# Start-up weight loads split and reordered; context split, query-input transposes and second score half moved within the attention steps

A Trainium2 kernel in raw Bass, reviewed for correctness before it was run.

## The reference

~~~python
import numpy as np
import jax
import jax.numpy as jnp
def _softmax(x, axis=-1):
    return jax.nn.softmax(x, axis=axis)
def _gelu(x):
    return jax.nn.gelu(x, approximate=True)
def _silu(x):
    return jax.nn.silu(x)
def _sigmoid(x):
    return jax.nn.sigmoid(x)
def _layernorm(x, axis=-1, eps=1e-05):
    m = jnp.mean(x, axis=axis, keepdims=True)
    v = jnp.var(x, axis=axis, keepdims=True)
    return (x - m) / jnp.sqrt(v + eps)
def _scatter_add(tgt, idx, src, axis=0):
    return tgt.at[idx].add(src)
def _segment_sum(src, seg, n):
    return jax.ops.segment_sum(src, seg, n)
kernel_name = 'mk_flamingo_gated_d1_seqx_r4_62d3a2'
def setup_inputs(seed: int=0):
    np.random.seed(seed)
    _w = jnp.asarray
    def _rec_inputs():
        import jax
        import jax.numpy as jnp
        _rk = jax.random.key(seed)
        x = -0.0003929 + 0.9999 * jax.random.normal(jax.random.fold_in(_rk, 1), (32, 100, 512), jnp.float32)
        _lenS = 100 - jax.random.randint(jax.random.fold_in(_rk, 7), (32,), 0, max(1, 100 // 4) + 1, jnp.int32)
        _lenS2 = 361 - jax.random.randint(jax.random.fold_in(_rk, 8), (32,), 0, max(1, 361 // 4) + 1, jnp.int32)
        _ctx_1024P = jax.random.normal(jax.random.fold_in(_rk, 11), (32, 16, 256), jnp.float32)
        _ctx_1024c = jax.random.dirichlet(jax.random.fold_in(_rk, 511), 0.3 * jnp.ones((16,), jnp.float32), (32, 361))
        _ctx_1024t = jnp.einsum('bsk,bkd->bsd', _ctx_1024c, _ctx_1024P)
        _ctx_1024t = _ctx_1024t * jax.lax.rsqrt(jnp.mean(jnp.square(_ctx_1024t)) + 1e-12) * 0.953939
        ctx_1024 = 0.000227908 + 0.99994 * (_ctx_1024t + 0.3 * jax.random.normal(jax.random.fold_in(_rk, 611), (32, 361, 256), jnp.float32))
        _g = jax.random.normal(jax.random.fold_in(_rk, 9001), (2, 1), jnp.float32)
        _g = jnp.sign(_g) * jnp.maximum(jnp.abs(_g), 1.0) + (_g == 0) * 1.0
        g_xattn = _g[0]
        g_ffn = _g[1]
        return (x, ctx_1024, g_xattn, g_ffn)
    x, ctx_1024, g_xattn, g_ffn = _rec_inputs()
    def _L0_xattn_setup():
        import jax, jax.numpy as jnp
        import numpy as np
        EPS = 1e-05
        def rmsnorm(x, g, eps=EPS):
            var = jnp.mean(jnp.square(x), axis=-1, keepdims=True)
            return x * jax.lax.rsqrt(var + eps) * g
        key = jax.random.key(seed)
        ks = jax.random.split(key, 8)
        B, Sq, Skv = (2, 1024, 128)
        dim, cdim, H, D = (512, 256, 16, 128)
        inner = H * D
        s = lambda f: 1.0 / np.sqrt(f)
        return {'hidden_states': jax.random.normal(ks[0], (B, Sq, dim), jnp.float32), 'encoder_hidden_states': jax.random.normal(ks[1], (B, Skv, cdim), jnp.float32), 'Wq': jax.random.normal(ks[2], (dim, inner), jnp.float32) * s(dim), 'Wk': jax.random.normal(ks[3], (cdim, inner), jnp.float32) * s(cdim), 'Wv': jax.random.normal(ks[4], (cdim, inner), jnp.float32) * s(cdim), 'Wo': jax.random.normal(ks[5], (inner, dim), jnp.float32) * s(inner), 'gq': jnp.ones((D,), jnp.float32), 'gk': jnp.ones((D,), jnp.float32)}
    _L0_xattn_all = _L0_xattn_setup()
    _L0_xattn_in = {k: v for k, v in _L0_xattn_all.items() if k in ('Wq', 'Wk', 'Wv', 'Wo', 'gq', 'gk')}
    del _L0_xattn_all
    def _L0_ffn_setup():
        import jax, jax.numpy as jnp
        import numpy as np
        SWIGLU_ALPHA = 1.702
        SWIGLU_LIMIT = 7.0
        B, S, H, E, K, I = (2, 512, 512, 32, 4, 256)
        key = jax.random.key(seed)
        ks = jax.random.split(key, 8)
        return {'hidden_states': jax.random.normal(ks[0], (B, S, H), jnp.float32), 'gate_w': jax.random.normal(ks[1], (E, H), jnp.float32) * 0.02, 'gate_b': jnp.zeros((E,), jnp.float32), 'w_gate': jax.random.normal(ks[2], (E, H, I), jnp.float32) * 0.02, 'b_gate': jnp.zeros((E, I), jnp.float32), 'w_up': jax.random.normal(ks[3], (E, H, I), jnp.float32) * 0.02, 'b_up': jnp.zeros((E, I), jnp.float32), 'w_down': jax.random.normal(ks[4], (E, I, H), jnp.float32) * 0.02, 'b_down': jnp.zeros((E, H), jnp.float32)}
    _L0_ffn_all = _L0_ffn_setup()
    _L0_ffn_in = {k: v for k, v in _L0_ffn_all.items() if k in ('gate_w', 'gate_b', 'w_gate', 'b_gate', 'w_up', 'b_up', 'w_down', 'b_down')}
    del _L0_ffn_all
    return {'x': x, 'ctx_1024': ctx_1024, 'g_xattn': g_xattn, 'g_ffn': g_ffn, 'L0_xattn_Wq': _L0_xattn_in['Wq'], 'L0_xattn_Wk': _L0_xattn_in['Wk'], 'L0_xattn_Wv': _L0_xattn_in['Wv'], 'L0_xattn_Wo': _L0_xattn_in['Wo'], 'L0_xattn_gq': _L0_xattn_in['gq'], 'L0_xattn_gk': _L0_xattn_in['gk'], 'L0_ffn_gate_w': _L0_ffn_in['gate_w'], 'L0_ffn_gate_b': _L0_ffn_in['gate_b'], 'L0_ffn_w_gate': _L0_ffn_in['w_gate'], 'L0_ffn_b_gate': _L0_ffn_in['b_gate'], 'L0_ffn_w_up': _L0_ffn_in['w_up'], 'L0_ffn_b_up': _L0_ffn_in['b_up'], 'L0_ffn_w_down': _L0_ffn_in['w_down'], 'L0_ffn_b_down': _L0_ffn_in['b_down']}
def reference(x, ctx_1024, g_xattn, g_ffn, L0_xattn_Wq, L0_xattn_Wk, L0_xattn_Wv, L0_xattn_Wo, L0_xattn_gq, L0_xattn_gk, L0_ffn_gate_w, L0_ffn_gate_b, L0_ffn_w_gate, L0_ffn_b_gate, L0_ffn_w_up, L0_ffn_b_up, L0_ffn_w_down, L0_ffn_b_down):
    import jax
    import jax.numpy as jnp
    def _L0_xattn_ref(hidden_states, encoder_hidden_states, Wq, Wk, Wv, Wo, gq, gk):
        import jax, jax.numpy as jnp
        import numpy as np
        EPS = 1e-05
        def rmsnorm(x, g, eps=EPS):
            var = jnp.mean(jnp.square(x), axis=-1, keepdims=True)
            return x * jax.lax.rsqrt(var + eps) * g
        B, Sq, _ = hidden_states.shape
        Skv = encoder_hidden_states.shape[1]
        D = gq.shape[0]
        H = Wq.shape[1] // D
        scale = 1.0 / np.sqrt(D)
        q = (hidden_states @ Wq).reshape(B, Sq, H, D)
        k = (encoder_hidden_states @ Wk).reshape(B, Skv, H, D)
        v = (encoder_hidden_states @ Wv).reshape(B, Skv, H, D)
        q = rmsnorm(q, gq)
        k = rmsnorm(k, gk)
        scores = jnp.einsum('bqhd,bkhd->bhqk', q, k) * scale
        attn = jax.nn.softmax(scores, axis=-1)
        out = jnp.einsum('bhqk,bkhd->bqhd', attn, v)
        out = out.reshape(B, Sq, H * D)
        return out @ Wo
    def _L0_ffn_ref(hidden_states, gate_w, gate_b, w_gate, b_gate, w_up, b_up, w_down, b_down):
        import jax, jax.numpy as jnp
        import numpy as np
        SWIGLU_ALPHA = 1.702
        SWIGLU_LIMIT = 7.0
        B, S, H, E, K, I = (2, 512, 512, 32, 4, 256)
        Bb, Ss, Hh = hidden_states.shape
        x = hidden_states.reshape(-1, Hh)
        logits = x @ gate_w.T + gate_b
        topk_logits, topk_idx = jax.lax.top_k(logits, K)
        topk_weight = jax.nn.softmax(topk_logits.astype(jnp.float32), axis=-1)
        flat_idx = topk_idx.reshape(-1)
        xs = jnp.repeat(x, K, axis=0)
        order = jnp.argsort(flat_idx)
        xt = xs[order]
        gid = flat_idx[order]
        group_sizes = jnp.bincount(flat_idx, length=E).astype(jnp.int32)
        gate = jax.lax.ragged_dot(xt, w_gate, group_sizes) + b_gate[gid]
        up = jax.lax.ragged_dot(xt, w_up, group_sizes) + b_up[gid]
        gate = jnp.minimum(gate, SWIGLU_LIMIT)
        up = jnp.clip(up, -SWIGLU_LIMIT, SWIGLU_LIMIT)
        glu = gate * jax.nn.sigmoid(SWIGLU_ALPHA * gate)
        activated = (up + 1.0) * glu
        outs = jax.lax.ragged_dot(activated, w_down, group_sizes) + b_down[gid]
        inv = jnp.argsort(order)
        outs = outs[inv].reshape(-1, K, Hh)
        y = jnp.sum(outs * topk_weight[..., None], axis=1).astype(x.dtype)
        return y.reshape(Bb, Ss, Hh)
    x = x + jnp.tanh(g_xattn[0]) * _L0_xattn_ref(_layernorm(x, axis=-1), ctx_1024, L0_xattn_Wq, L0_xattn_Wk, L0_xattn_Wv, L0_xattn_Wo, L0_xattn_gq, L0_xattn_gk)
    x = x + jnp.tanh(g_ffn[0]) * _L0_ffn_ref(_layernorm(x, axis=-1), L0_ffn_gate_w, L0_ffn_gate_b, L0_ffn_w_gate, L0_ffn_b_gate, L0_ffn_w_up, L0_ffn_b_up, L0_ffn_w_down, L0_ffn_b_down)
    return x
_drawn_inputs = setup_inputs
def setup_inputs(seed=0):
    import zlib
    import numpy as np
    out = dict(_drawn_inputs(seed))
    spreads = {'L0_xattn_gq': (1.0, 0.2),
     'L0_xattn_gk': (1.0, 0.561),
     'L0_ffn_gate_b': (0.0, 0.273),
     'L0_ffn_b_gate': (0.0, 0.8),
     'L0_ffn_b_up': (0.0, 0.8),
     'L0_ffn_b_down': (0.0, 0.1)}
    factors = {'L0_ffn_w_up': 3.275}
    for name, (base, spread) in spreads.items():
        noise = np.random.default_rng([zlib.crc32(name.encode()), seed]).standard_normal(out[name].shape)
        drawn = base * np.exp(spread * noise) if base else spread * noise
        out[name] = jnp.asarray(drawn.astype(out[name].dtype))
    for name, factor in factors.items():
        out[name] = (out[name] * factor).astype(out[name].dtype)
    return out
~~~

## The kernel before

This version passed the check below.

Parts that the change does not touch are left out, as marked.

~~~python
from contextlib import ExitStack
import concourse.bass as bass
from concourse import mybir
from concourse.bass import ds
fp32 = mybir.dt.float32
f32r = mybir.dt.float32r
bf16 = mybir.dt.bfloat16
i32 = mybir.dt.int32
u32 = mybir.dt.uint32
ALU = mybir.AluOpType
ACT = mybir.ActivationFunctionType
X = mybir.AxisListType.X
class Uses:
    def __init__(self, per_pair, pairs):
        self.per_pair, self.pairs, self.count, self.pair = per_pair, pairs, 0, None
    def take(self):
        self.count += 1
        return self.count
    def at(self, use):
        return use if self.pair is None else use + (self.pair - 1) * self.per_pair
    def enter_loop(self, pair):
        self.pair, self.entered = pair, self.count
# ... lines 23 to 26 left out
def wait_for(eng, sem, value):
    if not isinstance(value, int) or value > 0:
        eng.wait_ge(sem, value)
def flamingo_block(nc, x, ctx, g_xattn, g_ffn, wq, wk, wv, wo, gq, gk,
                   gate_w, gate_b, w_gate, b_gate, w_up, b_up, w_down, b_down, out):
    B, SQ, DM = x.shape
    SK, DC = ctx.shape[1:]
    D = gq.shape[0]
    H = wq.shape[1] // D
    E, _, F = w_gate.shape
    TOPK = 4
    EPS = 1e-5
    PAIRS = B // 2
    GH = 4
    NG = H // GH
    UNITS = 2 * NG
    MC, CC = DM // 128, DC // 128
    KT = -(-SK // 128)
    KROWS = [min(128, SK - 128 * t) for t in range(KT)]
    ctxstack = ExitStack()
    with ctxstack as outer:
        def sem(name):
            return outer.enter_context(nc.semaphore(name))
        def keep(name, shape, dt=fp32):
            return outer.enter_context(nc.sbuf_tensor(name, shape, dt))
        bias_dram = nc.dram_tensor("bias_parts", (E, 3, 2 * F + DM), bf16, kind="Internal").ap()
        xn2_dram = nc.dram_tensor("xn2_rows", (B * SQ, DM), fp32, kind="Internal").ap()
# ... lines 54 to 63 left out
        def sb(name, shape, dt=fp32):
            return attn.enter_context(nc.sbuf_tensor(name, shape, dt))
        wq_sb = sb("wq_sb", [128, MC, H * D])
        whole = ExitStack()
        wk_whole = whole.enter_context(nc.sbuf_tensor("wk_whole", [128, CC, H * D], fp32))
        ctx_whole = whole.enter_context(nc.sbuf_tensor("ctx_whole", [128, 2, KT, DC], fp32))
        pT_whole = whole.enter_context(nc.sbuf_tensor("pT_whole", [128, KT, GH * SQ], fp32))
# ... lines 71 to 117 left out
        NT = -(-(B * SQ * TOPK + E * 127) // 128)
        XB = 4
        NT += -NT % XB
        NB = 4
        EW = MC * 2 * F + (F // 128) * DM
        FC = F // 128
        moe = ExitStack()
        def sm(name, shape, dt=fp32):
            return moe.enter_context(nc.sbuf_tensor(name, shape, dt))
# ... lines 127 to 137 left out
        def sr(name, shape, dt=fp32):
            return routing.enter_context(nc.sbuf_tensor(name, shape, dt))
# ... lines 140 to 168 left out
        shift = sr("shift", [SQ, E])
        place = sr("place", [SQ, B, E])
        wide = sr("wide", [SQ, max(TOPK * B, NT) * E])
        hot_place = wide[:, 0:TOPK * B * E].rearrange("p (k b e) -> p k b e", k=TOPK, b=B)
# ... lines 173 to 179 left out
        NH = 3
# ... lines 181 to 189 left out
        def st(name, shape, dt=fp32):
            return tiles.enter_context(nc.sbuf_tensor(name, shape, dt))
# ... lines 192 to 202 left out
        def ps(name, shape):
            return outer.enter_context(nc.psum_tensor(name, shape, fp32))
# ... lines 205 to 207 left out
        ps_act1 = ps("ps_act1", [128, 512])
        ps_dve = ps("ps_dve", [128, 512])
        act_bank = [ps_act0, ps_act1]
        HOT_SUM_STEP = 2 + TOPK + TOPK - 1
        ps_rank = ps_k[0:SQ, 0:2, :].rearrange("p a c -> p (a c)")[:, 0:B * E]
        ps_count = ps_s[0:SQ, :, :].rearrange("p a c -> p (a c)")[:, 0:B * E]
        ps_map = ps_dve
        ps_xT, ps_hT, ps_gu, ps_o = ps_act0, ps_act1, ps_s, [ps_dve, ps_k[:, 0, :]]
        ctx_loaded = [sem(f"ctx_loaded{r}") for r in range(2)]
        x_loaded = [sem(f"x_loaded{r}") for r in range(2)]
        xres_loaded = [sem(f"xres_loaded{r}") for r in range(2)]
        wk_loaded, wq_loaded, wv_loaded, wo_loaded = (sem(f"w{c}_loaded") for c in "kqvo")
        wk_split = sem("wk_split")
        ctxT_rounded = sem("ctxT_rounded")
        ctx_split = sem("ctx_split")
        pT_rounded = sem("pT_rounded")
        pT_split = sem("pT_split")
        small_loaded = sem("small_loaded")
        gatew_loaded = sem("gatew_loaded")
        consts_ready = sem("consts_ready")
        scalars_ready = sem("scalars_ready")
        ctx_free = sem("ctx_free")
        k_full = sem("k_full")
        ksq_ready = sem("ksq_ready")
        kss_ready = sem("kss_ready")
        kse_ready = sem("kse_ready")
        rk_ready = sem("rk_ready")
        kn_ready = sem("kn_ready")
        act_full = sem("act_full")
        act_drained = sem("act_drained")
        dve_full = sem("dve_full")
        dve_drained = sem("dve_drained")
        qse_ready = sem("qse_ready")
        rq_ready = sem("rq_ready")
        s_full = sem("s_full")
# ... lines 243 to 291 left out
        ACT_USES = UNITS * (GH + KT + CC) + 2 * NG
        DVE_USES = UNITS + 2 * 3 + NG + 2 * CC + 2
        class Span:
            def __init__(self, place, pair, prev, cur, nxt):
                self.place, self.pair, self.prev, self.cur, self.nxt = place, pair, prev, cur, nxt
            def unit(self, k):
                return self.prev if k < 0 else self.cur
            def batch(self, r):
                return self.prev if r < 0 else (self.cur if r < 2 else self.nxt)
        parts = [(slice(0, 128), slice(0, KT - 1)), (slice(0, KROWS[-1]), slice(KT - 1, KT))]
        probs_use = {}
        def run(eng, steps, uses=()):
# ... lines 304 to 314 left out
            for l in range(NG + 2):
                steps(Span("after", PAIRS, True, False, False), l)
        def rows(dram, batch):
            return dram[ds(batch, 1), :, :].rearrange("o s d -> (o s) d")
        def ctx_rows_in(eng, batch, slot):
            full = SK // 128
            src = rows(ctx, batch)
            eng.dma_start(ctx_whole[:, slot, 0:full, :],
                          src[0:full * 128, :].rearrange("(t p) c -> p t c", p=128)).then_inc(ctx_loaded[slot], 16)
# ... lines 324 to 327 left out
                eng.wait_ge(xn2_stored[r], 16 * PAIRS)
        block = outer.enter_context(nc.Block())
        def expert_tiles(eng, stage):
            stage(0, 0, (True, False, True))
            for j in range(1, XB):
                stage(j, j, (True, True, True))
            with eng.Fori(1, NT // XB - 1) as q:
                for i in range(XB):
                    stage(XB * q + i, i, (True, True, True))
            for i in range(XB):
                stage(NT - XB + i, i, (True, True, i < XB - 1))
            stage(NT, 0, (False, True, False))
        @block.sync
        def _(sp):
            ctx_rows_in(sp, 0, 0)
            for r in range(2):
                sp.dma_start(x_in[:, r, :], rows(x, r)).then_inc(x_loaded[r], 16)
            sp.dma_start(wq_sb[:], wq.rearrange("(c p) n -> p c n", p=128)).then_inc(wq_loaded, 16)
            sp.dma_start(wk_whole[:], wk.rearrange("(c p) n -> p c n", p=128)).then_inc(wk_loaded, 16)
            sp.dma_start(wv_sb[:], wv.rearrange("(c p) n -> p c n", p=128)).then_inc(wv_loaded, 16)
            sp.dma_start(wo_sb[:], wo.rearrange("(h p) n -> p h n", p=128)).then_inc(wo_loaded, 16)
            def residual_rows_in(p, r):
                wait_for(sp, x1_stored[r], 16 * p)
                wait_for(sp, xn2_stored[r], 16 * p)
                sp.dma_start(x1[:, r, :], rows(x, 2 * p + r)).then_inc(xres_loaded[r], 16)
            def steps(s, l):
                p = s.pair
                if l == 1:
                    if s.cur:
                        residual_rows_in(p, 0)
                    if s.nxt:
                        sp.wait_ge(qse_ready, NG * p + 1)
                        for r in range(2):
                            sp.dma_start(x_in[:, r, :], rows(x, 2 * p + 2 + r)).then_inc(x_loaded[r], 16)
                if l == 5 and s.cur:
                    residual_rows_in(p, 1)
                if l == 2 and s.cur:
                    wait_for(sp, ctx_free, 2 * p)
                    ctx_rows_in(sp, 2 * p + 1, 1)
                if l == 6 and s.nxt:
                    wait_for(sp, ctx_free, 2 * p + 1)
                    ctx_rows_in(sp, 2 * p + 2, 0)
                for at, rel in ((3, -1), (7, 0)):
                    if l == at and s.batch(rel):
                        sp.wait_ge(bn_ready[1], 2 * p + rel + 1)
                        sp.dma_start(rows(out, 2 * p + rel), x1[:, rel % 2, :]).then_inc(x1_stored[rel % 2], 16)
                for at, rel in ((4, -1), (0, -2)):
                    if l == at and s.batch(rel):
                        sp.wait_ge(xn2_ready, 2 * p + rel + 1)
                        sp.dma_start(xn2_dram[ds((2 * p + rel) * SQ, SQ), :], xn2[:, rel % 2, :])\
# ... lines 378 to 409 left out
        def _(pool):
            pool.dma_start(gq_col[:], gq.rearrange("(p o) -> p o", o=1)).then_inc(small_loaded, 16)
            pool.dma_start(gk_col[:], gk.rearrange("(p o) -> p o", o=1)).then_inc(small_loaded, 16)
            pool.dma_start(gx_row[:, 0:1], g_xattn.partition_broadcast(128)).then_inc(small_loaded, 16)
            pool.dma_start(gx_row[:, 1:2], g_ffn.partition_broadcast(128)).then_inc(small_loaded, 16)
            pool.dma_start(gate_bias[:], gate_b.partition_broadcast(SQ)).then_inc(small_loaded, 16)
            pool.dma_start(gwn_sb, gate_w).then_inc(gatew_loaded, 16)
            pool.memset(ident[:], 0.0).then_inc(consts_ready, 1)
            pool.memset(minus_half[:], -0.5).then_inc(consts_ready, 1)
# ... lines 419 to 423 left out
            pool.affine_select(out=ident[:], in_=ident[:], compare_op=ALU.not_equal, fill=1.0, base=0,
                               pattern=[[-1, 128]], channel_multiplier=1).then_inc(consts_ready, 1)
            def norm_root(kind, batch, r):
                pool.wait_ge(mv_ready[kind], batch + 1)
                pool.sem_inc(pool_turns, 1)
                pool.tensor_scalar(ln_var[:, kind, r, :], ln_mv[:, kind, r, 1:2], EPS, None, ALU.add)\
                    .then_inc(var_ready[kind], 1)
                pool.wait_ge(var_ready[kind], batch + 1)
                pool.tensor_tensor(ln_rstd[:, kind, r, :], ln_var[:, kind, r, :], minus_half[0:SQ, 0:1], ALU.pow)\
                    .then_inc(rstd_ready[kind], 1)
            def query_root(n, g):
                pool.wait_ge(qse_ready, n)
                pool.tensor_tensor(rq[:, g, :, :].rearrange("p h r -> p (h r)"), q_se[:],
                                   minus_half[0:SQ, 0:2 * GH], ALU.pow).then_inc(rq_ready, 1)
            def split_ctx(slot, batch):
                pool.wait_ge(ctxT_rounded, CC * (batch + 1))
                pool.sem_inc(pool_turns, 1)
                for rows_, ts in parts:
                    pool.tensor_copy(ctx_hi[rows_, slot, ts, :], ctx_whole[rows_, slot, ts, :]).then_inc(ctx_split, 1)
                pool.wait_ge(ctx_split, 4 * batch + 2)
                pool.sem_inc(pool_turns, 1)
                for rows_, ts in parts:
                    pool.tensor_tensor(ctx_lo[rows_, slot, ts, :], ctx_whole[rows_, slot, ts, :],
                                       ctx_hi[rows_, slot, ts, :].bitcast(fp32), ALU.subtract).then_inc(ctx_split, 1)
            for r in range(2):
                norm_root(0, r, r)
            query_root(1, 0)
            def steps(s, l):
                p = s.pair
                n = UNITS * p + l
                def normalise_probs(hp, u):
                    pool.wait_ge(exp_done, GH * u + 2 * hp + 2)
                    pool.tensor_tensor(p_inv[:, 2 * hp:2 * hp + 2], p_sum[:, 2 * hp:2 * hp + 2],
                                       minus_one[0:SQ, 0:2], ALU.pow).then_inc(pinv_ready, 1)
                    pool.wait_ge(pinv_ready, 2 * u + hp + 1)
                    pr = probs[:, 2 * hp:2 * hp + 2, :]
                    pool.tensor_tensor(pr, pr, p_inv[:, 2 * hp:2 * hp + 2].unsqueeze(2)
                                       .broadcast_to([SQ, 2, SK]), ALU.mult).then_inc(probs_ready, 1)
                if s.unit(l - 2):
                    normalise_probs(1, n - 2)
                for at, rel in ((1, 0), (5, 1)):
                    if l == at and s.cur:
                        split_ctx(rel, 2 * p + rel)
                if s.cur:
                    pool.wait_ge(kss_ready, n + 1)
                    pool.sem_inc(pool_turns, 1)
                    pool.tensor_scalar(k_se[:], k_ss[:], D * EPS, None, ALU.add).then_inc(kse_ready, 1)
                    pool.wait_ge(kse_ready, n + 1)
                    pool.tensor_tensor(rk[:].rearrange("p t h -> p (t h)"), k_se[:].rearrange("p t h -> p (t h)"),
                                       minus_half[:, 0:KT * GH], ALU.pow).then_inc(rk_ready, 1)
                if l == 7 and s.nxt:
                    query_root(NG * p + 5, 0)
                if l in (0, 1, 2) and s.cur:
                    query_root(NG * p + l + 2, l + 1)
                for at, r in ((2, 0), (3, 1)):
                    if l == at and s.nxt:
                        norm_root(0, 2 * p + 2 + r, r)
                if s.unit(l - 1):
                    normalise_probs(0, n - 1)
                for at, rel in ((3, -1), (7, 0)):
                    if l == at and s.batch(rel):
                        norm_root(1, 2 * p + rel, rel % 2)
            run(pool, steps)
            pool.wait_ge(top_ready, 2 * B)
            attention_stored(pool)
            pool.iota(iota_e_i[:], pattern=[[1, E]], base=0, channel_multiplier=0).then_inc(moe_consts, 1)
            pool.iota(iota_l_i[:], pattern=[[1, 128]], base=0, channel_multiplier=0).then_inc(moe_consts, 1)
            pool.iota(iota_t_i[:], pattern=[[1, NT]], base=0, channel_multiplier=0).then_inc(moe_consts, 1)
            pool.iota(token_i[:], pattern=[[SQ, B]], base=1, channel_multiplier=1).then_inc(moe_consts, 1)
            pool.memset(before[:], 1.0).then_inc(moe_consts, 1)
            pool.memset(ones_sq[:], 1.0).then_inc(moe_consts, 1)
            pool.memset(ones_eb[:], 1.0).then_inc(moe_consts, 1)
            pool.memset(ones3[:], 1.0).then_inc(moe_consts, 1)
            pool.wait_ge(moe_consts, 8)
            pool.affine_select(out=before[:], in_=before[:], compare_op=ALU.is_gt, fill=0.0, base=0,
                               pattern=[[1, SQ]], channel_multiplier=-1).then_inc(moe_consts, 1)
            pool.wait_ge(bias_loaded, 48)
            pool.tensor_copy(b_part[:, 0, :], b_nat[:]).then_inc(bias_step, 1)
            pool.wait_ge(bias_step, 1)
            pool.tensor_tensor(b_rest[:, 0, :], b_nat[:], b_part[:, 0, :], ALU.subtract).then_inc(bias_step, 1)
# ... lines 504 to 528 left out
            AHEAD = 5
# ... lines 530 to 544 left out
        def _(act):
            act.wait_ge(small_loaded, 16 * 5)
            act.activation(tanh_x[:], gx_row[:, 0:1], ACT.Tanh).then_inc(scalars_ready, 1)
            act.activation(tanh_f[:], gx_row[:, 1:2], ACT.Tanh).then_inc(scalars_ready, 1)
# ... lines 549 to 568 left out
            def steps(s, l):
                p = s.pair
                n = UNITS * p + l
                def drain_probs(t):
                    drain(pT_whole[0:KROWS[t], t, :], lambda bank: bank[0:KROWS[t], 0:GH * SQ], GH * SQ)
                def drain_keys(h):
                    drain(kT[:, h, :], lambda bank: bank[:, 0:SK], SK)
                def drain_mix(c):
                    drain(mixT[:, c, :], lambda bank: bank[:, 0:GH * SQ], GH * SQ)
                def exponentials(hp, lag):
                    u, g, r = n - lag, (l - lag) % NG, (l - lag) % UNITS // NG
# ... lines 580 to 590 left out
                if s.unit(l - 1):
                    for h in range(GH // 2, GH):
                        drain_keys(h)
                if s.cur:
                    act.wait_ge(k_full, n + 1)
                    act.activation(kn[:].rearrange("p t h d -> p (t h d)"),
# ... lines 597 to 600 left out
                if s.unit(l - 2):
                    for t in range(KT):
                        drain_probs(t)
                    probs_use[s.place, l] = uses.count
                if s.unit(l - 1):
                    exponentials(0, 1)
                if (l in (6, 7) and s.nxt) or (l in (0, 1) and s.cur):
                    for t in range(2):
                        drain_queries({6: 0, 7: 1, 0: 2, 1: 3}[l], t)
# ... lines 610 to 646 left out
        def _(dve):
            dve.wait_ge(small_loaded, 16 * 5)
            dve.tensor_scalar(gqk[:], gq_col[:], gk_col[:, 0:1], None, ALU.mult).then_inc(scalars_ready, 1)
            dve.wait_ge(scalars_ready, 3)
# ... lines 651 to 653 left out
            def next_full():
                u = uses.take()
                dve.wait_ge(dve_full, uses.at(u))
            def norm_stats(kind, batch, r, src):
                dve.bn_stats(ln_stats[:, kind, r, :], src).then_inc(bn_ready[kind], 1)
                dve.wait_ge(bn_ready[kind], batch + 1)
                dve.sem_inc(dve_turns, 1)
                dve.bn_aggr(ln_mv[:, kind, r, :], ln_stats[:, kind, r, :]).then_inc(mv_ready[kind], 1)
            def normalise(kind, batch, r, dst, src, done):
                dve.wait_ge(rstd_ready[kind], batch + 1)
                dve.tensor_scalar(dst, src, ln_mv[:, kind, r, 0:1], ln_rstd[:, kind, r, 0:1],
                                  ALU.subtract, ALU.mult).then_inc(done, 1)
            def drain_ctxT(slot, batch):
                for c in range(CC):
                    next_full()
                    dve.tensor_copy(ctxT_hi[:, slot, c, 0:SK], ps_dve[:, 0:SK]).then_inc(ctxT_rounded, 1)
                    dve.wait_ge(ctxT_rounded, CC * batch + c + 1)
                    dve.tensor_tensor(ctxT_lo[:, slot, c, 0:SK], ps_dve[:, 0:SK],
                                      ctxT_hi[:, slot, c, 0:SK].bitcast(fp32), ALU.subtract).then_inc(dve_drained, 1)
            def drain_xT(r):
                next_full()
                dve.tensor_copy(xT[:, :, r, :], ps_dve[:, 0:MC * SQ].rearrange("p (c q) -> p c q", c=MC))\
# ... lines 676 to 685 left out
            for r in range(2):
                dve.wait_ge(x_loaded[r], 16)
                norm_stats(0, r, r, x_in[:, r, :])
                normalise(0, r, r, x_in[:, r, :], x_in[:, r, :], xn_ready)
            for r in range(2):
                drain_xT(r)
            dve.wait_ge(wk_loaded, 16)
            dve.tensor_copy(wk_hi[:], wk_whole[:]).then_inc(wk_split, 1)
            dve.wait_ge(wk_split, 1)
            dve.tensor_tensor(wk_lo[:], wk_whole[:], wk_hi[:].bitcast(fp32), ALU.subtract).then_inc(wk_split, 1)
            drain_query_sums(0)
            def steps(s, l):
                p = s.pair
                n = UNITS * p + l
                def maxima(hp):
                    u, g, r = n - 1, (l - 1) % NG, (l - 1) % UNITS // NG
                    dve.wait_ge(s_full, 2 * u + hp + 1)
                    dve.tensor_reduce(s_max[:, hp, :], ps_s[0:SQ, :, 0:SK], X, ALU.max).then_inc(smax_ready, 1)
                    dve.wait_ge(smax_ready, 2 * u + hp + 1)
                    dve.scalar_tensor_tensor(s_bias[:, hp, :], s_max[:, hp, :], -1.0,
                                             rq[:, g, 2 * hp:2 * hp + 2, r], ALU.mult, ALU.mult)\
                       .then_inc(sbias_ready, 1)
                if (l == 7 and s.nxt) or (l in (0, 1, 2) and s.cur):
                    drain_query_sums(NG * p + (l + 1) % UNITS if l < 7 else NG * (p + 1))
                for at, rel in ((4, -1), (0, -2)):
                    if l == at and s.batch(rel):
                        next_full()
                        dve.tensor_copy(xn2T[:].rearrange("p c q -> p (c q)"), ps_dve[:, 0:MC * SQ])\
                           .then_inc(dve_drained, 1)
                for at, rel in ((1, -2), (5, -1)):
                    if l == at and s.batch(rel):
                        b, r = 2 * p + rel, rel % 2
                        next_full()
                        dve.tensor_tensor(logits[:, r, :], ps_dve[0:SQ, 0:E], gate_bias[:], ALU.add)\
                           .then_inc(dve_drained, 1)
                        dve.wait_ge(dve_drained, uses.at(uses.count))
                        dve.sem_inc(dve_turns, 1)
                        dve.max(best[:], logits[:, r, :]).then_inc(best_ready, 1)
                        dve.wait_ge(best_ready, 2 * b + 1)
                        dve.sem_inc(dve_turns, 1)
                        dve.max_index(best_index[:], best[:], logits[:, r, :]).then_inc(best_ready, 1)
                        dve.tensor_copy(top_value[:, ds(b, 1), :].rearrange("p o k -> p (o k)"), best[:, 0:TOPK])\
                           .then_inc(top_ready, 1)
                        dve.wait_ge(best_ready, 2 * b + 2)
                        dve.tensor_copy(top_index[:, ds(b, 1), :].rearrange("p o k -> p (o k)"), best_index[:, 0:TOPK])\
                           .then_inc(top_ready, 1)
                for at, r in ((4, 0), (5, 1)):
                    if l == at and s.nxt:
                        drain_xT(r)
                if (l == 3 and s.cur) or (l == 7 and s.nxt):
                    drain_ctxT((l // NG + 1) % 2, 2 * p + (l + 1) // NG)
                if s.cur:
                    dve.wait_ge(ksq_ready, n + 1)
                    dve.tensor_reduce(k_ss[:], kn[:], X, ALU.add).then_inc(kss_ready, 1)
                if s.unit(l - 1):
                    dve.wait_ge(rq_ready, (NG * p + (l - 1) % NG + 1) if l > 0 else NG * p)
                    maxima(0)
                for at, r in ((2, 0), (3, 1)):
                    if l == at and s.nxt:
                        dve.wait_ge(x_loaded[r], 16 * (p + 2))
                        norm_stats(0, 2 * p + 2 + r, r, x_in[:, r, :])
                if s.cur:
                    dve.wait_ge(rk_ready, n + 1)
                    dve.tensor_tensor(kn[:].rearrange("p t h d -> p (t h) d"),
                                      ps_k[:].rearrange("p t (h d) -> p (t h) d", h=GH),
                                      rk[:].rearrange("p t h -> p (t h)").unsqueeze(2)
                                      .broadcast_to([128, KT * GH, D]), ALU.mult).then_inc(kn_ready, 1)
                for at, r in ((2, 0), (3, 1)):
                    if l == at and s.nxt:
                        normalise(0, 2 * p + 2 + r, r, x_in[:, r, :], x_in[:, r, :], xn_ready)
                if s.unit(l - 2):
                    use = probs_use[s.place, l]
                    dve.wait_ge(act_drained, use + (p - 1) * ACT_USES if s.place == "loop" else use)
                    for rows_, ts in parts:
                        dve.tensor_copy(pT_hi[rows_, ts, :], pT_whole[rows_, ts, :]).then_inc(pT_rounded, 1)
                for at, rel in ((3, -1), (7, 0)):
                    if l == at and s.batch(rel):
                        b, r = 2 * p + rel, rel % 2
                        next_full()
# ... lines 765 to 781 left out
                for at, rel in ((3, -1), (7, 0)):
                    if l == at and s.batch(rel):
                        r = rel % 2
                        normalise(1, 2 * p + rel, r, xn2[:, r, :], x1[:, r, :], xn2_ready)
# ... lines 786 to 827 left out
            then(dve.tensor_tensor(count[:], count[:], shift[:].unsqueeze(2).broadcast_to([SQ, E, B]), ALU.add))
            then(dve.tensor_tensor(place[:], ps_rank.rearrange("p (b e) -> p b e", b=B),
                                   count[:].rearrange("p e b -> p b e"), ALU.add))
            for k in range(TOPK):
                then(dve.tensor_tensor(hot_place[:, k, :, :], hot[:, k, :, :], place[:], ALU.mult))
            then(dve.tensor_reduce(slot_f[:], hot_place, X, ALU.add))
            then(dve.tensor_copy(slot_i[:], slot_f[:]))
# ... lines 835 to 860 left out
            def stage(j, i, has):
                r = i % 2
                if not has[0]:
                    return
                dve.wait_ge(gu_full, j + 1)
# ... lines 866 to 876 left out
        def _(pe):
# ... lines 878 to 889 left out
            def transpose_ctx(slot, batch_of_slot, c):
# ... lines 891 to 896 left out
                last.then_inc(dve_full, 1)
            def transpose_x(r, batch):
                pe.wait_ge(xn_ready, batch + 1)
                bank = dve_use()
                for c in range(MC):
                    last = transpose(bank[:, SQ * c:SQ * c + SQ], x_in[:, r, 128 * c:128 * c + 128], SQ)
                last.then_inc(dve_full, 1)
            def queries(g):
                for t in range(2):
                    bank = act_use()
                    for j in range(2):
                        h = GH * g + 2 * t + j
                        for c in range(MC):
                            last = mm(bank[:, 2 * SQ * j:2 * SQ * (j + 1)], wq_sb[:, c, D * h:D * h + D],
                                      xT[:, c, :, :].rearrange("p r q -> p (r q)"), start=(c == 0), stop=(c == MC - 1))
                    last.then_inc(act_full, 1)
# ... lines 913 to 915 left out
                for h in range(GH):
                    for r in range(2):
                        last = mm(bank[0:SQ, 2 * h + r:2 * h + r + 1], q_sq[:, h, SQ * r:SQ * r + SQ], ones_col[:],
                                  start=True, stop=True)
                last.then_inc(dve_full, 1)
            query_uses = []
            pe.wait_ge(consts_ready, 7)
            pe.wait_ge(gatew_loaded, 16)
            bank = dve_use()
            for c in range(MC):
                last = transpose(bank[:, E * c:E * c + E], gwn_sb[:, 128 * c:128 * c + 128], E)
            last.then_inc(dve_full, 1)
            for c in range(CC):
                transpose_ctx(0, 0, c)
            for r in range(2):
                transpose_x(r, r)
            pe.wait_ge(dve_drained, dves.count)
            pe.wait_ge(wq_loaded, 16)
            queries(0)
            query_uses.append(acts.count)
            query_sums()
            queries(1)
            query_uses.append(acts.count)
            pe.wait_ge(wk_split, 2)
            pe.wait_ge(wv_loaded, 16)
            pe.wait_ge(wo_loaded, 16)
            def steps(s, l):
                p = s.pair
                n = UNITS * p + l
                new, mid, late, old = s.cur, s.unit(l - 1), s.unit(l - 2), s.unit(l - 3)
                mid_g, mid_slot = (l - 1) % NG, (l - 1) % UNITS // NG
                old_g, old_slot = (l - 3) % NG, (l - 3) % UNITS // NG
                kT_uses, mix_uses = [], []
                def raw_keys(t, c):
                    slot, g = l // NG, l % NG
                    for rows_part, weights_part in ((ctxT_hi, wk_lo), (ctxT_hi, wk_hi), (ctxT_lo, wk_hi)):
                        last = mm(ps_k[:, t, :], rows_part[:, slot, c, 128 * t:128 * t + 128],
                                  weights_part[:, c, GH * D * g:GH * D * (g + 1)],
                                  start=(c == 0 and weights_part is wk_lo),
                                  stop=(c == CC - 1 and rows_part is ctxT_lo))
                    if t == KT - 1 and c == CC - 1:
                        last.then_inc(k_full, 1)
                def transpose_xn2(rel):
                    r = rel % 2
                    pe.wait_ge(xn2_ready, 2 * p + rel + 1)
                    bank = dve_use()
                    for c in range(MC):
                        last = transpose(bank[:, SQ * c:SQ * c + SQ], xn2[:, r, 128 * c:128 * c + 128], SQ)
                    last.then_inc(dve_full, 1)
                def gate_logits():
                    bank = dve_use()
                    for c in range(MC):
                        last = mm(bank[0:SQ, 0:E], xn2T[:, c, :], gwT[:, c, :], start=(c == 0), stop=(c == MC - 1))
                    last.then_inc(dve_full, 1)
                def short_uses():
                    if (l == 7 and s.nxt) or (l in (0, 1, 2) and s.cur):
                        yield query_sums
                    for at, rel in ((4, -1), (0, -2)):
                        if l == at and s.batch(rel):
                            yield lambda: transpose_xn2(rel)
                    for at, rel in ((1, -2), (5, -1)):
                        if l == at and s.batch(rel):
                            yield gate_logits
                    for at, r in ((4, 0), (5, 1)):
                        if l == at and s.nxt:
                            yield lambda: transpose_x(r, 2 * p + 2 + r)
                    if (l == 3 and s.cur) or (l == 7 and s.nxt):
                        slot = (l // NG + 1) % 2
                        for c in range(CC):
                            yield lambda: transpose_ctx(slot, p if slot else p + 1, c)
                        ctx_use[0] = dves.count
                def transpose_probs(t):
                    bank = act_use()
                    for h in range(GH):
                        last = transpose(bank[0:KROWS[t], SQ * h:SQ * h + SQ],
                                         probs[:, h, 128 * t:128 * t + KROWS[t]], SQ)
                        if t == 0 and h == 0 and old and old_g == NG - 1:
                            last.then_inc(ctx_free, 1)
                    last.then_inc(act_full, 1)
                def transpose_keys(h):
                    bank = act_use()
                    for t in range(KT):
                        last = transpose(bank[:, 128 * t:128 * t + KROWS[t]], kn[0:KROWS[t], t, h, :],
                                         KROWS[t])
                    last.then_inc(act_full, 1)
                    kT_uses.append(acts.count)
                def scores(hp):
                    u = n - 1
                    pe.wait_ge(act_drained, acts.at(kT_uses[2 * hp + 1]))
# ... lines 1005 to 1025 left out
                for i in range(KT * CC):
                    if new:
                        raw_keys(i // CC, i % CC)
                    if mid and i < GH:
                        if i == 0:
                            pe.wait_ge(kn_ready, n)
                        transpose_keys(i)
                    if i % 2 == 1:
                        next(short, lambda: None)()
                for use in short:
                    use()
# ... lines 1037 to 1041 left out
                if late:
                    pe.wait_ge(probs_ready, 2 * (n - 2) + 2)
                    transpose_probs(0)
                if mid:
                    scores(0)
                if late:
                    for t in range(1, KT):
                        transpose_probs(t)
                for at, rel in ((3, -1), (7, 0)):
                    if l == at and s.batch(rel):
                        bank = dve_use()
                        for h in range(H):
                            last = mm(bank[0:SQ, :], oT[:, h, :], wo_sb[:, h, :], start=(h == 0), stop=(h == H - 1))
                        last.then_inc(dve_full, 1)
                if (l in (6, 7) and s.nxt) or (l in (0, 1) and s.cur):
                    queries({6: 0, 7: 1, 0: 2, 1: 3}[l])
                    query_uses.append(acts.count)
                if old:
                    pe.wait_ge(act_drained, acts.at(mix_uses[-1]))
                    bank = dve_use()
                    for h in range(GH):
                        for c in range(CC):
                            last = mm(bank[:, SQ * h:SQ * h + SQ],
                                      wv_sb[:, c, D * (GH * old_g + h):D * (GH * old_g + h + 1)],
                                      mixT[:, c, SQ * h:SQ * h + SQ], start=(c == 0), stop=(c == CC - 1))
                    last.then_inc(dve_full, 1)
                if mid:
                    scores(1)
            ctx_use = [dves.count]
            run(pe, steps, [acts, dves])
            pe.wait_ge(picks_done, HOT_SUM_STEP)
            for lhs, dst in ((before, ps_rank), (ones_sq, ps_count)):
                for c in range(0, B * E, 512):
                    w = min(512, B * E - c)
                    last = mm(dst[:, c:c + w], lhs[:], hot_sum[:].rearrange("p b e -> p (b e)")[:, c:c + w],
                              start=True, stop=True)
                last.then_inc(ranks_full, 1)
            for m in range(TOPK * B):
                pe.wait_ge(vals_ready, 2 * m + 2)
                mm(ps_map[:, 0:2 * NT], hot_lo[:, m % NH, :], hot_val[:, m % NH, :, :].rearrange("p a t -> p (a t)"),
                   start=(m == 0), stop=(m == TOPK * B - 1)).then_inc(map_step, 1)
            def transpose_tile(j, i):
                pe.wait_ge(x_gathered[i], 16 // XB * (j - i) + 16)
                wait_for(pe, xT_drained, j)
# ... lines 1086 to 1125 left out
NAMES = ["x", "ctx_1024", "g_xattn", "g_ffn", "L0_xattn_Wq", "L0_xattn_Wk", "L0_xattn_Wv", "L0_xattn_Wo",
         "L0_xattn_gq", "L0_xattn_gk", "L0_ffn_gate_w", "L0_ffn_gate_b", "L0_ffn_w_gate", "L0_ffn_b_gate",
         "L0_ffn_w_up", "L0_ffn_b_up", "L0_ffn_w_down", "L0_ffn_b_down"]
def kernel(**inputs):
# ... lines 1130 to 1134 left out
    for name in NAMES:
        a = np.ascontiguousarray(inputs[name])
        arrays[f"in_{name}"] = a
        args.append(nc.dram_tensor(f"in_{name}", a.shape, mybir.dt.from_np(a.dtype), kind="ExternalInput").ap())
    shape = inputs["x"].shape
    args.append(nc.dram_tensor("out", shape, fp32, kind="ExternalOutput").ap())
# ... lines 1141 to 1144 left out
~~~

## The change

The change shortens start-up and tightens the steady attention loop. Wq is loaded as its first head group and then the rest, so queries can start sooner, and the tensor engine waits for Wv and Wo only at the step that first needs them. In the loop, the Pool engine splits the context rows after its latency-critical work. The x transpose goes ahead of the xn2 transpose, and on output steps the second half of the scores is issued before the value projection, so it does not wait for the output bank to drain.

~~~diff
--- before.py
+++ after.py
@@ -221,8 +221,9 @@
         ctxT_rounded = sem("ctxT_rounded")
         ctx_split = sem("ctx_split")
         pT_rounded = sem("pT_rounded")
         pT_split = sem("pT_split")
+        wq0_loaded = sem("wq0_loaded")
         small_loaded = sem("small_loaded")
         gatew_loaded = sem("gatew_loaded")
         consts_ready = sem("consts_ready")
         scalars_ready = sem("scalars_ready")
@@ -341,10 +342,17 @@
         def _(sp):
             ctx_rows_in(sp, 0, 0)
             for r in range(2):
                 sp.dma_start(x_in[:, r, :], rows(x, r)).then_inc(x_loaded[r], 16)
-            sp.dma_start(wq_sb[:], wq.rearrange("(c p) n -> p c n", p=128)).then_inc(wq_loaded, 16)
+            sp.wait_ge(small_loaded, 16 * 5)
+            sp.wait_ge(gatew_loaded, 16)
+            for r in range(2):
+                sp.wait_ge(x_loaded[r], 16)
+            wq_rows = wq.rearrange("(c p) n -> p c n", p=128)
+            sp.dma_start(wq_sb[:, :, 0:GH * D], wq_rows[:, :, 0:GH * D]).then_inc(wq0_loaded, 16)
             sp.dma_start(wk_whole[:], wk.rearrange("(c p) n -> p c n", p=128)).then_inc(wk_loaded, 16)
+            sp.wait_ge(wk_loaded, 16)
+            sp.dma_start(wq_sb[:, :, GH * D:], wq_rows[:, :, GH * D:]).then_inc(wq_loaded, 16)
             sp.dma_start(wv_sb[:], wv.rearrange("(c p) n -> p c n", p=128)).then_inc(wv_loaded, 16)
             sp.dma_start(wo_sb[:], wo.rearrange("(h p) n -> p h n", p=128)).then_inc(wo_loaded, 16)
             def residual_rows_in(p, r):
                 wait_for(sp, x1_stored[r], 16 * p)
@@ -460,11 +468,8 @@
                     pool.tensor_tensor(pr, pr, p_inv[:, 2 * hp:2 * hp + 2].unsqueeze(2)
                                        .broadcast_to([SQ, 2, SK]), ALU.mult).then_inc(probs_ready, 1)
                 if s.unit(l - 2):
                     normalise_probs(1, n - 2)
-                for at, rel in ((1, 0), (5, 1)):
-                    if l == at and s.cur:
-                        split_ctx(rel, 2 * p + rel)
                 if s.cur:
                     pool.wait_ge(kss_ready, n + 1)
                     pool.sem_inc(pool_turns, 1)
                     pool.tensor_scalar(k_se[:], k_ss[:], D * EPS, None, ALU.add).then_inc(kse_ready, 1)
@@ -482,8 +487,11 @@
                     normalise_probs(0, n - 1)
                 for at, rel in ((3, -1), (7, 0)):
                     if l == at and s.batch(rel):
                         norm_root(1, 2 * p + rel, rel % 2)
+                for at, rel in ((1, 0), (5, 1)):
+                    if l == at and s.cur:
+                        split_ctx(rel, 2 * p + rel)
             run(pool, steps)
             pool.wait_ge(top_ready, 2 * B)
             attention_stored(pool)
             pool.iota(iota_e_i[:], pattern=[[1, E]], base=0, channel_multiplier=0).then_inc(moe_consts, 1)
@@ -706,8 +714,10 @@
                                              rq[:, g, 2 * hp:2 * hp + 2, r], ALU.mult, ALU.mult)\
                        .then_inc(sbias_ready, 1)
                 if (l == 7 and s.nxt) or (l in (0, 1, 2) and s.cur):
                     drain_query_sums(NG * p + (l + 1) % UNITS if l < 7 else NG * (p + 1))
+                if l == 4 and s.nxt:
+                    drain_xT(0)
                 for at, rel in ((4, -1), (0, -2)):
                     if l == at and s.batch(rel):
                         next_full()
                         dve.tensor_copy(xn2T[:].rearrange("p c q -> p (c q)"), ps_dve[:, 0:MC * SQ])\
@@ -728,11 +738,10 @@
                            .then_inc(top_ready, 1)
                         dve.wait_ge(best_ready, 2 * b + 2)
                         dve.tensor_copy(top_index[:, ds(b, 1), :].rearrange("p o k -> p (o k)"), best_index[:, 0:TOPK])\
                            .then_inc(top_ready, 1)
-                for at, r in ((4, 0), (5, 1)):
-                    if l == at and s.nxt:
-                        drain_xT(r)
+                if l == 5 and s.nxt:
+                    drain_xT(1)
                 if (l == 3 and s.cur) or (l == 7 and s.nxt):
                     drain_ctxT((l // NG + 1) % 2, 2 * p + (l + 1) // NG)
                 if s.cur:
                     dve.wait_ge(ksq_ready, n + 1)
@@ -929,24 +938,26 @@
                 transpose_ctx(0, 0, c)
             for r in range(2):
                 transpose_x(r, r)
             pe.wait_ge(dve_drained, dves.count)
-            pe.wait_ge(wq_loaded, 16)
+            pe.wait_ge(wq0_loaded, 16)
             queries(0)
             query_uses.append(acts.count)
             query_sums()
+            pe.wait_ge(wq_loaded, 16)
             queries(1)
             query_uses.append(acts.count)
             pe.wait_ge(wk_split, 2)
-            pe.wait_ge(wv_loaded, 16)
-            pe.wait_ge(wo_loaded, 16)
             def steps(s, l):
                 p = s.pair
                 n = UNITS * p + l
                 new, mid, late, old = s.cur, s.unit(l - 1), s.unit(l - 2), s.unit(l - 3)
                 mid_g, mid_slot = (l - 1) % NG, (l - 1) % UNITS // NG
                 old_g, old_slot = (l - 3) % NG, (l - 3) % UNITS // NG
                 kT_uses, mix_uses = [], []
+                if s.place == "first" and l == 3:
+                    pe.wait_ge(wv_loaded, 16)
+                    pe.wait_ge(wo_loaded, 16)
                 def raw_keys(t, c):
                     slot, g = l // NG, l % NG
                     for rows_part, weights_part in ((ctxT_hi, wk_lo), (ctxT_hi, wk_hi), (ctxT_lo, wk_hi)):
                         last = mm(ps_k[:, t, :], rows_part[:, slot, c, 128 * t:128 * t + 128],
@@ -969,17 +980,18 @@
                     last.then_inc(dve_full, 1)
                 def short_uses():
                     if (l == 7 and s.nxt) or (l in (0, 1, 2) and s.cur):
                         yield query_sums
+                    if l == 4 and s.nxt:
+                        yield lambda: transpose_x(0, 2 * p + 2)
                     for at, rel in ((4, -1), (0, -2)):
                         if l == at and s.batch(rel):
                             yield lambda: transpose_xn2(rel)
                     for at, rel in ((1, -2), (5, -1)):
                         if l == at and s.batch(rel):
                             yield gate_logits
-                    for at, r in ((4, 0), (5, 1)):
-                        if l == at and s.nxt:
-                            yield lambda: transpose_x(r, 2 * p + 2 + r)
+                    if l == 5 and s.nxt:
+                        yield lambda: transpose_x(1, 2 * p + 3)
                     if (l == 3 and s.cur) or (l == 7 and s.nxt):
                         slot = (l // NG + 1) % 2
                         for c in range(CC):
                             yield lambda: transpose_ctx(slot, p if slot else p + 1, c)
@@ -1055,8 +1067,11 @@
                         last.then_inc(dve_full, 1)
                 if (l in (6, 7) and s.nxt) or (l in (0, 1) and s.cur):
                     queries({6: 0, 7: 1, 0: 2, 1: 3}[l])
                     query_uses.append(acts.count)
+                output_step = l in (3, 7) and s.batch(l - 7)
+                if mid and output_step:
+                    scores(1)
                 if old:
                     pe.wait_ge(act_drained, acts.at(mix_uses[-1]))
                     bank = dve_use()
                     for h in range(GH):
@@ -1064,9 +1079,9 @@
                             last = mm(bank[:, SQ * h:SQ * h + SQ],
                                       wv_sb[:, c, D * (GH * old_g + h):D * (GH * old_g + h + 1)],
                                       mixT[:, c, SQ * h:SQ * h + SQ], start=(c == 0), stop=(c == CC - 1))
                     last.then_inc(dve_full, 1)
-                if mid:
+                if mid and not output_step:
                     scores(1)
             ctx_use = [dves.count]
             run(pe, steps, [acts, dves])
             pe.wait_ge(picks_done, HOT_SUM_STEP)
~~~

## The check

The check is the build for the chip, then a run in the instruction-level simulator with its race detector on. The run must end, and the outputs must be finite and agree with the reference within bounds. The ways it can end:

A. it passes
B. a data race: two accesses to the same memory (SBUF, PSUM or DRAM) that nothing orders, a PSUM bank conflict among them
C. a semaphore race: a wait that different increments can meet, or an increment or clear that is not ordered with a wait and can change what the wait sees
D. deadlock or hang: instructions wait on each other for ever, whether the build finds the cycle, the simulator stops, or the run times out
E. NaN or inf turns up in an output or on the way
F. wrong values: finite, but they differ from the reference by more than the check allows
G. a read of memory that was never written or still holds another tile's data, or an access out of bounds
H. the build refuses the kernel: no space, an operand or instruction that the hardware rules do not allow, or a check of the builder such as low-precision accumulation
I. the chip stops the program with an error

## The review, before the run

**Value projection and `scores(1)` (riskiest).** `output_step` is true at l=3 when `batch(-4)` is prev and at l=7 when `batch(0)` is cur. These are the same conditions as `((3, -1), (7, 0))`, and the two `if mid` branches are complementary, so `scores(1)` is issued exactly once.
- Deadlock: `scores(1)` needs drained keys and, for the reuse of `ps_s`, the first half consumed. That half comes from `maxima(0)` on DVE and `exponentials(0, 1)` on ACT. DVE reaches `maxima(0)` before the output drain, and neither needs this step's value projection.
- Bank order: `scores(1)` takes no `dve_use` or `act_use`. The `ps_dve` sequence stays output, then value projection.
- Lost implication: on output steps `s_full` no longer implies that the projection has finished reading `mixT`. ACT next writes `mixT` only after an `act_full` from the following step's mix matmuls, which come later in PE order. The Trainium skill's TensorE page states that matmuls start and complete in program order, so this hazard is closed.

**`ps_dve` order at l=4 and l=5.** The single bank needs PE and DVE to agree.
- l=4: PE yields `transpose_x(0, …)` then `transpose_xn2`. DVE runs `drain_xT(0)` then the `xn2T` copy.
- l=5: both do gate logits, then x row 1.
- First has no xn2 at l=4; last and after have no x. Both sides agree, and `DVE_USES` is unchanged because this is only a permutation.
- `transpose_x(0, 2p+2)` waits for `xn_ready` at 2p+3, which DVE's step 2 supplies. `transpose_x(1, 2p+3)` waits for 2p+4, from step 3.
- The l=5 projection still follows both x drains before the l=6 queries. In the loop and last pairs the l=4 projection still separates the `xn2T` drain from the l=5 gate logits.
- The lambdas run before the generator resumes, so captured loop variables are right.

**Context split on Pool.** `split_ctx` moves to the end of steps 1 and 5. The first consumer of each slot is the mix for `old`, at l=3 and l=7.
- Pool's extra waits before the split are step-1 or step-5 work, such as `exp_done` for the first half of unit n-1. None needs the l=3 or l=7 mix.
- Its inputs, `ctxT_rounded` at 2(2p+1) and 2(2p+2), come from DVE's previous l=7 (or start-up) and l=3.
- `ctx_split` still gains four per batch in batch order, so the internal wait `4 * batch + 2` holds.
- Overwriting `ctx_hi` is still ordered through `ctx_free`, the context load, the transpose and `ctxT_rounded`.
- Reloading `ctx_whole` remains behind `ctx_free`, which follows mix work that needs the split.

**Wq.** `GH * D` is 512. `queries(0)` reads columns 0–511 after `wq0_loaded`. `queries(1)` reads 512–1023 after `wq_loaded`, and later groups inherit that wait. The remaining Wq load may run during `queries(0)`, but its bytes are disjoint. The regions interleave per chunk, so only a detector using bounding ranges would object. Together the slices cover all 2048 columns.

**Wv and Wo.** The first Wv read is at l=3 (`old` = unit 0) and the first Wo read at l=7. Waits at the top of first-pair step 3 cover both, and later trips follow in PE order. This relies on the hidden `run` naming its peeled pair `"first"`. That label deserves the least trust, because a mismatch would drop both waits.

**SP start-up waits.** Pool issues five small loads, 5×16 = 80, and one gate load of 16 without waiting on SP. `x_loaded` reaches 16 from loads already issued. `wk_loaded` is awaited after its DMA. DVE splits wk independently of the later Wq load, so no cycle forms. `x_loaded` gets its next increment only after `qse_ready`, past every start-up wait.

**Other.** One extra semaphore is a small build risk. Shapes, dtypes and arithmetic are unchanged, and both Wq DMAs keep 128 partitions and contiguous last dimensions. No new uninitialised read appears.

Chances: A 87%, B 5%, C 1%, D 3%, E 0.5%, F 1.5%, G 1%, H 1%, I 0%.

Forecast: A.

## The result

The version passed the check.

## Which parts matter

Each of these was run through the same check:

- the change without its part at lines 710 to 933 (from `for at, rel in ((4, -1), (0, -2)):`) of the kernel before: gave wrong values ("output 0 (32, 100, 512): relative error 2.101e-01 (under 2e-2 is asked for); farthest at (28, 10, 20): 1.6860675811767578 for 0.31362825632095337")
- the change without its part at lines 937 to 941 (from `queries(1)`) of the kernel before: failed with a data race ("RaceCondition: Single-core race (core 0) / READ(wq_sb) without proper synchronization with prior op WRITE(wq_sb) that updates wq_loaded to 16, but this READ only waited on wq_loaded >= 0. The prior op is SDMA packets on HWDGE queue of SP (qSPDynamicHW) engines 0,1,2,3,4,5,6,7,8,9,10,11,12,13,14,15 (#6 on engine 0). / Prior Instruction I-63 :  SP DMACopy wait:S[wk_loaded]>=16 out=[dt.float32@wq_sb_set+512:[[8192, 128], [2048, 4], [1, 1536]]] in=[dt.float32@in_L0_xattn_Wq_set+512:[[2048, 128], [262144, 4], [1, 1536]]] queue=qSPDynamicHW mode=Copy oob_is_er")

## Why

The version passed with the race detector on. Two runs with a part left out show which pieces carry weight.

**The `ps_dve` order at l=4.** The tensor engine and the vector engine count uses of one bank, and neither names what is in it. The tensor engine now yields `yield lambda: transpose_x(0, 2 * p + 2)` before `transpose_xn2(rel)`. The vector engine matches it with `if l == 4 and s.nxt:` and `drain_xT(0)` ahead of the `xn2T` copy. At l=5 both sides keep gate logits first and x row 1 second.

The run without lines 710 to 933 put the vector engine back to the old order while the tensor engine kept the new one. It gave wrong values: "relative error 2.101e-01". In the steps where both uses exist, the first drain copies the x transpose into `xn2T` and the second copies the xn2 transpose into `xT[:, :, 0, :]`. The counts of `dve_full` and `dve_drained` still fit and the shapes are alike, so the mix-up shows only in the numbers.

With both uses present for loop pairs 1 to 14, the swapped x rows belong to batches `2p + 2`, the even ones from 4 to 30. The farthest element lies in batch 28, which agrees. It is weak support, because the gate logits of batches `2p - 1`, the odd ones from 1 to 27, are wrong too, so most batches would agree.

That run also restored `pe.wait_ge(wq_loaded, 16)` before `queries(0)`, so it does not separate the two edits. The swap explains the error by reading; a run with only the swap was not run.

**The second Wq load.** `queries(0)` reads columns 0 to 511 behind `pe.wait_ge(wq0_loaded, 16)`. `queries(1)` reads columns 512 to 1023 behind the new `pe.wait_ge(wq_loaded, 16)`.

The run without lines 937 to 941 lost that wait and raced: "this READ only waited on wq_loaded >= 0". The writer it names has `wq_sb_set+512` and rows of 1536 elements, which is the second load. Later groups inherit the wait by tensor-engine order.

No wait of the tensor engine orders `queries(0)` against this second load, yet the full version passed. Disjoint columns were therefore accepted. The two loads have their own semaphores, in line with the rule in the Trainium skill, "DMA: Bandwidth & Descriptors", of one semaphore for each transfer in flight.

**Wv and Wo.** The waits moved to `if s.place == "first" and l == 3:`. The first projection with `old` true is at l=3 and the first output matmul at l=7, so one wait at l=3 covers both and all later trips. A label that `run` never sets would drop both waits; that was not run. The Wq run kept the start-up waits as well, so it says nothing about this move.

**`scores(1)` on output steps.** The branches `if mid and output_step:` and `if mid and not output_step:` exclude each other, so `s_full` keeps its count. The call takes no `dve_use()`, so the bank order stays output, then projection. The next writing of `mixT` follows an `act_full` from mix matmuls later in tensor-engine order.

**`split_ctx`.** It moves to the end of Pool's steps 1 and 5. Its results are first used by the mix for `old` at l=3 and l=7, and `ctx_split` still gains four per batch.

The last two moves, and the start-up waits on the sync engine, rest on reading and on the pass of the whole. No run isolates them, and `run`, `dve_use`, most of `scores` and the mix matmuls lie in left-out lines.

## On a chip

The pass shows values and ordering in the simulator; whether the reordering saves time on a chip is not shown. The Trainium skill, "SBUF — State Buffer", describes an exclusive port pair shared by VectorE and GpSimd, so the moved `split_ctx` may meet other Vector work there, which changes timing and not results.

## The review in hindsight

The review forecast A and was right. The deciding step was to list, for each l, the uses of `ps_dve` on both engines: "PE yields `transpose_x(0, …)` then `transpose_xn2`. DVE runs `drain_xT(0)` then the `xn2T` copy." The run with the vector-engine half left out gave wrong values, so this was the right place to compare. The Wq step, "`queries(1)` reads 512–1023 after `wq_loaded`", is confirmed by the race seen without that wait.

Its doubt that "only a detector using bounding ranges would object" is settled by the pass: nothing was reported for `queries(0)` beside the second Wq load.

It named the `"first"` label as the place of least trust. `run` lies in left-out lines, so that was fair.

One point was left unsaid. The review called the `scores(1)` move riskiest, and its chance of 1.5% for F covers the whole change, not the `ps_dve` pairing alone. The review did not say that a mismatch there would keep every count intact and show only as wrong values.

## What to carry to other kernels

Where two engines hand over one bank by counts alone, list the uses in order on both sides whenever one side is reordered. A mismatch of order alone keeps the counts and can come out as wrong values, with no race reported. When a load is split in two so that one part can be awaited without the other, give each part its own semaphore and check that every engine that reads a part has a wait before its first read of it; without the second wait the run here raced.
